# A change to a kernel

A Trainium2 kernel in raw Bass. Each change is traced through the code before it is run; then its result is given, and at the end why.

## The inputs

From the reference program:

~~~python
kernel_name = 'mk_flamingo_gated_d1_seqx_r4_a84ed0'
~~~

The reference program's inputs, by name, type and shape:

~~~text
x: float32 [1, 2048, 256]
ctx_768: float32 [1, 1601, 192]
g_xattn: float32 [1]
g_ffn: float32 [1]
L0_xattn_Wq: float32 [256, 256]
L0_xattn_bq: float32 [256]
L0_xattn_Wk: float32 [192, 256]
L0_xattn_bk: float32 [256]
L0_xattn_Wv: float32 [192, 256]
L0_xattn_bv: float32 [256]
L0_xattn_W1: float32 [256, 512]
L0_xattn_b1: float32 [512]
L0_xattn_W2: float32 [512, 256]
L0_xattn_b2: float32 [256]
L0_ffn_Wg: float32 [256, 16]
L0_ffn_bg: float32 [16]
L0_ffn_w1: float32 [16, 256, 256]
L0_ffn_b1: float32 [16, 1]
L0_ffn_w2: float32 [16, 256, 256]
L0_ffn_b2: float32 [16, 1]
L0_ffn_w3: float32 [16, 256, 256]
L0_ffn_b3: float32 [16, 1]
~~~

## The kernel

This version passes the check below. Parts that the changes do not touch are left out, as marked.

~~~python
import concourse.bass as bass
from concourse import mybir
from contextlib import ExitStack
F32, BF16, U32, I32 = mybir.dt.float32, mybir.dt.bfloat16, mybir.dt.uint32, mybir.dt.int32
ALU, ACT, AX = mybir.AluOpType, mybir.ActivationFunctionType, mybir.AxisListType
T, D, C, S = 2048, 256, 192, 1601
H, DH = 16, 16
FF = 2 * D
EX, TOP = 16, 64
EPS = 1e-5
SCALE = 1.0 / DH ** 0.5
QB = 512
NB = T // QB
HG = 4
NG = H // HG
STEPS = NB * NG
QT = QB // 128
KT = -(-S // 128)
KLAST = S - (KT - 1) * 128
TILES = HG * KT
RING = 3
# ... lines 22 to 24 left out
REST = S - WIDE * 512
# ... lines 26 to 29 left out
PARTS = 3 * DH * 2
LATE_LOADS = 9
HM = 8
CH = C // 2
K_WORDS, Q_WORDS, V_WORDS = HG * S // 2, HG * QB // 2, KT * HG * (DH + 1)
GROUP_WORDS = K_WORDS + Q_WORDS + V_WORDS
EXPERT_WORDS = 2 * D
FIT = [0, 0, 2 * GROUP_WORDS // EXPERT_WORDS, 3 * GROUP_WORDS // EXPERT_WORDS, 3 * EX]
PROJ = ([("k", 0, c, n) for c, n in CHUNKS] + [("k", 1, *CHUNKS[0]), ("q", 0, 0, QB)]
        + [("k", 1, c, n) for c, n in CHUNKS[1:]] + [("q", 1, 0, QB)] + [("q", m, b * QB, QB) for b in range(1, NB) for m in (0, 1)])
NPROJ = len(PROJ)
ON_GPSIMD = [4] + list(range(6, NPROJ))
# ... lines 42 to 49 stand in the diff
TC = 256
NC = (T - QB) // TC
LAST0 = EX * TOP
def offsets():
    p = list(range(128))
    return ([TC * (i % NC) for i in p], [TOP * NC * i for i in p],
            [i % 2 * TOP * EX // 2 + i // 2 - (LAST0 - TOP) for i in p],
            *([T - QB + t * 128 + i for i in p] for t in range(QT)))
# ... lines 58 to 62 left out
def plan(n):
    units = []
    if n >= NG:
        units += MLP_UNITS if n % NG == 0 else LN_UNITS if n % NG == 1 else []
    if n < STEPS - 1:
        units = units + [(NEG_AT, "neg")]
    return sorted(units, key=lambda u: u[0])
def spare_bank_order():
# ... lines 71 to 80 stand in the diff
def ring_bank(j, per_step):
    return 1 if j == per_step - 1 else j % RING
def ring_wait(j, per_step):
    bank = ring_bank(j, per_step)
    before = [k for k in range(j) if ring_bank(k, per_step) == bank]
    if before:
        return before[-1] + 1
    return max(k for k in range(per_step) if ring_bank(k, per_step) == bank) + 1 - per_step
class Step:
    def __init__(self, n0, r=None):
        self.n0, self.r, self.g = n0, r, n0 % NG
    def after(self, k):
        return Step(self.n0 + k, self.r)
# ... lines 94 to 102 stand in the diff
    def halves(self, scale):
        const = self.n0 // 2 * scale
        return const if self.r is None else self.r * (NG // 2 * scale) + const
def wait(eng, sem, value):
    if not isinstance(value, int) or value > 0:
        eng.wait_ge(sem, value)
def run_steps(eng, step):
    for n in range(STEPS):
        step(Step(n))
def row_max_chunks(n0):
    out = []
    for q in range(QT):
        ahead, t = 1 + (q + LEAD) // QT, (q + LEAD) % QT
        if n0 + ahead < STEPS:
            out += [(ahead, t, h, c) for h, c in TILE_CHUNK_KEYS]
    return out
def flamingo(nc, const, x, ctx_t, wq, b_qk, wk, wv, bv, w1, b1, w2, b2, wg, bg, gates, ew, eb, out):
    es = ExitStack()
    with es:
        def sb(name, shape, dt):
            return es.enter_context(nc.sbuf_tensor(name, shape, dt))
        def pb(name, shape, dt):
            return es.enter_context(nc.psum_tensor(name, shape, dt))
        def sem(name):
            return es.enter_context(nc.semaphore(name))
        def dram(name, shape, dt):
            return nc.dram_tensor(name, shape, dt, kind="Internal").ap()
        region = sb("region", [128, 3 * EX * 2 * D], F32)
        k_rows, q_rows, v_cols = [], [], []
        for g in range(NG):
            at = g * GROUP_WORDS
# ... lines 134 to 145 left out
        att_t = xn_t[:, 4 * QB:6 * QB].rearrange("p (k n) -> p k n", k=2)
        xn2_t = xn_t[:, 6 * QB:8 * QB].rearrange("p (k n) -> p k n", k=2)
        ctx_sb = sb("ctx_sb", [128, 2, S], F32)
        logits = ctx_sb[0:EX, :, :].rearrange("p k s -> p (k s)")[:, 0:T]
# ... lines 150 to 157 left out
        wg_sb = sb("wg_sb", [128, 2, EX], F32)
        bg_sb = sb("bg_sb", [EX, 1], F32)
        eb_sb = sb("eb_sb", [128, 3, EX // 2], F32)
        gate_in = sb("gate_in", [128, 2], F32)
        gate = sb("gate", [128, 2], F32)
        eps = sb("eps", [128, 1], F32)
        ident = sb("ident", [128, 128], F32)
        spread = sb("spread", [128, 2, 128], F32)
# ... lines 166 to 171 stand in the diff
        xn2_id = sb("xn2_id", [128, QT * (D + 1)], F32)
        xn2_rows = xn2_id[:, :].rearrange("p (t d) -> p t d", t=QT)
        xn2 = xn2_rows[:, :, 0:D]
        last_id = xn2_id[:, :].bitcast(U32).rearrange("p (t d) -> p t d", t=QT)[:, :, D]
        att_raw = sb("att_raw", [128, 2, QB], F32)
        den = sb("den", [128, H * QB // 128], F32)
        den_inv = sb("den_inv", [128, H * QB // 128], F32)
        rden = sb("rden", [128, QB], F32)
        pv_raw = sb("pv_raw", [128, 2, QB], F32)
# ... lines 181 to 185 left out
        split_own = sb("split_own", [128, 2, 7 * QB // 2], F32)
        def three_parts(buf):
            return buf.bitcast(BF16).rearrange("p (j n) -> p j n", j=3)
        SPLIT = [(buf[:, 0:QB], buf[:, QB:2 * QB], three_parts(buf[:, 2 * QB:7 * QB // 2]))
                 for buf in (p_flat[:, 0:4 * QB], p_flat[:, 4 * QB:8 * QB], split_own[:, 0, :], split_own[:, 1, :])]
        x2_flat, pv_flat = (b[:, :, :].rearrange("p a n -> p (a n)") for b in (x2, pv_raw))
        SPLIT += [(att_raw[:, 0, :], att_raw[:, 1, :], three_parts(pv_flat[:, 0:3 * QB // 2])),
                  (x2_flat[:, 0:QB], x2_flat[:, QB:2 * QB], three_parts(cand_space[:, 0:3 * QB // 2]))]
        q_scr = [dram(f"q_scr{m}", [3, 128, T], BF16) for m in range(2)]
        k_scr = [dram(f"k_scr{m}", [3, 128, S], BF16) for m in range(2)]
        xn2_scr = dram("xn2_scr", [T - QB, D], F32)
        logit_scr = dram("logit_scr", [EX, T - QB], F32)
        cand_scr = dram("cand_scr", [EX * NC, TOP], F32)
# ... lines 199 to 210 stand in the diff
        b2_scaled, x_biased = sem("b2_scaled"), sem("x_biased")
        ln_stat, ln_mean, ln_std, ln_rstd, ln_out = (
            sem("ln_stat"), sem("ln_mean"), sem("ln_std"), sem("ln_rstd"), sem("ln_out"))
        xt_filled, xt_free = sem("xt_filled"), sem("xt_free")
        proj_filled, proj_free, part1_ready = sem("proj_filled"), sem("proj_free"), sem("part1_ready")
        part2_ready = sem("part2_ready")
        split_v, split_g = sem("split_v"), sem("split_g")
        stored = [sem(f"stored{c}") for c in range(NPROJ)]
        k_relaid = [sem(f"k_relaid{g}") for g in range(NG)]
        q_loaded = [sem(f"q_loaded{g}") for g in range(NG)]
        a_filled, a_free, neg_ready = sem("a_filled"), sem("a_free"), sem("neg_ready")
        spare_filled, spare_free = sem("spare_filled"), sem("spare_free")
        neg_split, neg_rows = sem("neg_split"), sem("neg_rows")
        scores_ready, exp_done, pv_done, pv_out = (
            sem("scores_ready"), sem("exp_done"), sem("pv_done"), sem("pv_out"))
# ... lines 226 to 231 stand in the diff
        cand_pos = cand_space[0:EX * NC, TC + TOP:TC + 2 * TOP].bitcast(U32)
        cand_id = cand_space[0:EX * NC, TC + 2 * TOP:TC + 3 * TOP].bitcast(U32)
        cand_e = cand_space[0:EX, TC + 3 * TOP:TC + (3 + NC) * TOP]
        finalists = sb("finalists", [EX, TOP + QB], F32)
        early_pos = sb("early_pos", [EX, TOP], U32)
        top_v = sb("top_v", [EX, TOP], F32)
        top_pos = sb("top_pos", [EX, TOP], U32)
        place = sb("place", [EX, TOP], F32)
        place_tmp = sb("place_tmp", [EX, 2, TOP], F32)
        weight = sb("weight", [EX, TOP], F32)
# ... lines 242 to 247 left out
        token_odd = sb("token_odd", [TOP, PAIRS], U32)
        zeros = sb("zeros", [128, D], F32)
        tok_flat = split_own[:, :, :].rearrange("p a n -> p (a n)")[:, 0:PAIRS * (D + 1)]
# ... lines 251 to 253 left out
        early_ids = sem("early_ids")
# ... lines 255 to 257 left out
        w_in = [sem(f"w_in{l}") for l in range(3)]
        chunk_in, cand_ready, cand_stored, cand_id_stored, cand_e_in = (
            sem("chunk_in"), sem("cand_ready"), sem("cand_stored"), sem("cand_id_stored"), sem("cand_e_in"))
        early_step, early_stored, top_step = sem("early_step"), sem("early_stored"), sem("top_step")
        place_ready, slots_filled, place_in = sem("place_ready"), sem("slots_filled"), sem("place_in")
        sum_ready, weight_ready, weight_in = sem("sum_ready"), sem("weight_ready"), sem("weight_in")
        negtop_ready, top_exp, last_logits = sem("negtop_ready"), sem("top_exp"), sem("last_logits")
        token_in = [sem(f"token_in{a}") for a in range(EX // 2)]
        token_f_ready, odd_filled, odd_ready = sem("token_f_ready"), sem("odd_filled"), sem("odd_ready")
        zeros_ready, odd_zero = sem("zeros_ready"), sem("odd_zero")
        x_gathered = [sem(f"x_gathered{a}") for a in range(EX // 2)]
        t_filled, t_free, l_filled = sem("t_filled"), sem("t_free"), sem("l_filled")
        relu_done, y_ready = sem("relu_done"), sem("y_ready")
        scattered = [sem(f"scattered{h}") for h in range(2)]
        merged = sem("merged")
# ... lines 273 to 279 left out
        block = es.enter_context(nc.Block())
        def part(c, j, n):
            return SPLIT[c % SPLIT_BUFS][2][:, 2 - j if PROJ[c][0] == "k" else j, 0:n]
        NEG_DMAS, ATT_DMAS = 3 * 16, HG * 16
# ... lines 284 to 292 left out
        def _(sp):
# ... lines 294 to 315 left out
            def load_mlp():
# ... lines 317 to 322 left out
                sp.dma_start(wg_sb[:, :, :], wg.rearrange("(k p) o -> p k o", k=2)).then_inc(mlp_in, 16)
                sp.dma_start(bg_sb[:, :], bg).then_inc(mlp_in, 16)
# ... lines 325 to 333 left out
            def relay_k(g):
                m, h0 = g * HG // HM, g * HG % HM
                for c in range(NPROJ):
                    if PROJ[c][:2] == ("k", m):
                        sp.wait_ge(stored[c], 16)
                for row, parts in ((0, 3), (3, 2), (5, 1)):
                    src = k_scr[m][3 - parts:3, :, :].rearrange("j (d h) n -> (j d) h n", h=HM)
                    sp.dma_start(k_rows[g][row * DH:(row + parts) * DH, :, :],
                                 src[:, h0:h0 + HG, :]).then_inc(k_relaid[g], 16)
            def load_q(s):
                m, h0 = s.g * HG // HM, s.g * HG % HM
                for row, parts in ((0, 3), (3, 2), (5, 1)):
                    src = q_scr[m][0:parts, :, :].rearrange("j (d h) n -> (j d) h n", h=HM)
                    sp.dma_start(q_rows[s.g][row * DH:(row + parts) * DH, :, :],
                                 src[:, h0:h0 + HG, bass.ds(s.block(scale=QB), QB)]).then_inc(q_loaded[s.g], 16)
            def put_neg(s):
                for j in range(3):
                    sp.wait_ge(neg_split, s.count(3, j + 1))
                    sp.dma_start(q_rows[s.g][PARTS + j:PARTS + j + 1, :, :].rearrange("p h n -> p (h n)"),
                                 neg_parts[:, j, :]).then_inc(neg_rows, 16)
# ... lines 354 to 366 stand in the diff
                sp.dma_start(rden[0:H, :], den_inv[:, :]).then_inc(rden_ready, 16)
            def store_x2(b):
                wait(sp, spare_free, b.use("w2_1") + 1)
                sp.dma_start(out[bass.ds(b.block(scale=QB), QB), :].rearrange("(t p) d -> p t d", p=128),
                             x2[:, :, :]).then_inc(x2_free, 16)
            def store_xn2(b):
                wait(sp, ln_out, b.block(1, QT) + NB * QT)
                place, rows = ((row_table[LAST0:LAST0 + QB, :], xn2_rows) if b.n0 == STEPS - 1 else
                               (xn2_scr[bass.ds(b.block(scale=QB), QB), :], xn2))
                sp.dma_start(place.rearrange("(t p) d -> p t d", p=128), rows).then_inc(xn2_free, 16)
            def store_logits(b):
                wait(sp, spare_free, b.use("lg") + 1)
                sp.dma_start(logit_scr[:, bass.ds(b.block(scale=QB), QB)],
                             logits[:, bass.ds(b.block(scale=QB), QB)]).then_inc(logit_stored, 16)
# ... lines 381 to 411 left out
            def step(s):
                if s.n0 >= 1:
                    move_attention(s.after(-1))
                if s.n0 == STEPS - 2:
                    sp.wait_ge(logit_stored, 16 * (NB - 1))
# ... lines 417 to 419 left out
                if s.n0 == 1:
                    for c in range(9, NPROJ):
                        sp.wait_ge(stored[c], 16)
                prev = Step(s.n0 - NG, s.r)
                if s.n0 > NG and s.g == 1:
                    store_x2(prev)
                if s.n0 + 2 < STEPS:
# ... lines 427 to 433 stand in the diff
                if s.n0 + 1 < STEPS:
                    put_neg(s.after(1))
            run_steps(sp, step)
            last = Step(STEPS - 1)
            sp.wait_ge(cand_ready, 25)
            sp.dma_start(cand_scr, cand).then_inc(cand_stored, 16)
            sp.dma_start(cand_id_scr.rearrange("(p n) o -> p (n o)", n=TOP), cand_id).then_inc(cand_id_stored, 16)
            sp.wait_ge(cand_stored, 16)
            sp.dma_start(cand_e, cand_scr.rearrange("(e c) n -> e (c n)", e=EX)).then_inc(cand_e_in, 16)
            move_attention(last)
            move_inverses(last)
# ... lines 445 to 450 left out
            store_xn2(last)
            store_x2(last)
        @block.gpsimd
        def _(pool):
            for i, c in enumerate(ON_GPSIMD):
                n = PROJ[c][3]
                full, rest, _ = SPLIT[c % SPLIT_BUFS]
                pool.wait_ge(part1_ready, c + 1)
                pool.tensor_tensor(out=rest[:, 0:n], in0=full[:, 0:n], in1=part(c, 0, n),
                                   op=ALU.subtract).then_inc(split_g, 1)
# ... lines 461 to 472 stand in the diff
                        pool.wait_ge(token_in[a], count)
                    pool.indirect_dma_start(into(a), None, table, bass.IndirectOffsetOnAxis(index[:, a:a + 1], 0),
                                            bounds_check=rows - 1).then_inc(sems[a], 16)
            def id_of(a):
                return token_slot[:, a:a + 1]
# ... lines 478 to 483 left out
            gather(range(PAIRS), id_of, token_in, cand_id_scr, place_slot, EX * NC * TOP, 0)
            pool.wait_ge(xn2_free, 16 * (NB - 1) + 1)
            gather(range(PAIRS), row_of, x_gathered, xn2_scr, token_slot, T - QB, 16)
            pool.tensor_copy(tok_id, token_slot[:, :]).then_inc(early_ids, 1)
            pool.wait_ge(early_stored, 16)
            pool.wait_ge(xn2_free, 16 * NB + 1)
# ... lines 490 to 492 left out
            pool.wait_ge(x2_free, 16 * NB + 1)
# ... lines 494 to 508 left out
            pool.dma_start(out.rearrange("(p t) d -> p (t d)", p=256), odd_sum.rearrange("(p t) d -> p (t d)", p=256),
                           accum_op=ALU.add, max_dma_last_dim=8 * D * 4).then_inc(merged, 16)
            pool.wait_ge(merged, 16)
        @block.scalar
        def _(act):
            act.wait_ge(eps_ready, 1)
            def block_std(b):
                act.wait_ge(ln_mean, QT * (b + 1))
                tiles = slice(b * QT, (b + 1) * QT)
                act.activation(std[:, tiles], moments[:, tiles, 1], ACT.Sqrt, bias=eps[:, :]).then_inc(ln_std, 1)
            def transposed_x(b):
                for k in range(2):
                    act.wait_ge(xt_filled, 2 * b + k + 1)
                    act.activation(xn_tv[:, k, b * QB:(b + 1) * QB], (ps_m if k == 0 else ps_v)[:, :],
                                   ACT.Copy).then_inc(xt_free, 1)
            def projected(c):
# ... lines 525 to 527 left out
                act.wait_ge(proj_filled, fill + 1)
                if c >= SPLIT_BUFS:
                    act.wait_ge(stored[c - SPLIT_BUFS], 16)
                act.activation(full[:, 0:n], ps_s[:, fill % RING, 0:n], ACT.Identity,
                               bias=bqk[:, 0 if kind == "q" else 1, m:m + 1]).then_inc(proj_free, 1)
# ... lines 533 to 538 left out
            def values(v):
                keys = 128 if v < KT - 1 else KLAST
                fill = FILLS.index(("v", v))
                act.wait_ge(proj_filled, fill + 1)
                if v == 0:
                    act.wait_ge(v_ones, NG)
                for g in range(NG):
                    cols = slice(g * HG * DH, (g + 1) * HG * DH)
                    last = act.activation(v_cols[g][0:keys, v, :, 0:DH],
                                          ps_s[0:keys, fill % RING, cols].rearrange("p (h d) -> p h d", h=HG),
                                          ACT.Copy)
                last.then_inc(proj_free, 1)
# ... lines 551 to 573 left out
            for c in range(NPROJ - SPLIT_BUFS, NPROJ):
# ... lines 575 to 577 left out
            def unit(s, name):
                b = Step(s.n0 - NG, s.r)
                ps_m = bank(s, name)
                if name.startswith("w1_"):
                    m = int(name[3])
                    wait(act, spare_filled, b.use(name) + 1)
                    act.activation(hidden[:, m, :], ps_m[:, :], ACT.Relu,
                                   bias=b1_sb[:, m:m + 1]).then_inc(spare_free, 1)
                elif name.startswith("tr"):
                    wait(act, spare_filled, b.use(name) + 1)
                    act.activation(xn2_t[:, int(name[2]), :], ps_m[:, :], ACT.Copy).then_inc(spare_free, 1)
# ... lines 589 to 598 stand in the diff
            def pv_copy(s):
                wait(act, pv_done, s.count(KT, KT))
                if s.n0 >= 2:
                    wait(act, att_moved[s.g % 2], s.halves(ATT_DMAS))
                    wait(act, den_moved[s.g % 2], s.halves(16))
                act.activation(pv_raw[:, s.g % 2, :], ps_v[:, :], ACT.Copy).then_inc(pv_out, 1)
            def step(s):
                units = dict()
                for kt, name in plan(s.n0):
                    units.setdefault(kt, []).append(name)
                for kt in range(KT):
                    keys = 128 if kt < KT - 1 else KLAST
                    for h in range(HG):
                        j = HG * kt + h
                        wait(act, scores_ready, s.count(TILES, j + 1))
                        if h == 0 and s.n0 * KT + kt >= 2:
                            wait(act, pv_done, s.count(KT, kt - 1))
                        act.activation(probs[0:keys, (s.g * KT + kt) % 2, h, :], score_bank(s, j)[0:keys, :], ACT.Exp,
# ... lines 617 to 631 stand in the diff
                unit(past, name)
            act.wait_ge(negtop_ready, 1)
            act.wait_ge(spare_free, len(ORDER))
            act.activation(xn_t[0:EX, 0:T], logits[:, :], ACT.Exp, bias=neg_top,
                           accum_out=exp_sum).then_inc(sum_ready, 1)
            act.wait_ge(place_ready, 2)
            act.activation(weight[:, :], top_v[:, :], ACT.Exp, bias=neg_top).then_inc(top_exp, 1)
            for a, l in RELUS:
                act.wait_ge(l_filled, ITEMS.index((a, l)) + 1)
                act.activation(h_out[:, a, :], ps_l[a % 3][:, 0:D], ACT.Relu,
                               bias=eb_sb[:, l, a:a + 1]).then_inc(relu_done, 1)
# ... lines 643 to 648 stand in the diff
                    dve.bn_stats(stats[:, t0 + t, :], src[:, t, :]).then_inc(ln_stat, 1)
                aggregate(base, t0)
            def aggregate(base, t0=0):
                wait(dve, ln_stat, base + QT)
                if not isinstance(base, int):
                    dve.memset(carrier[:, 0:1], 0.0)
                for t in range(QT):
# ... lines 656 to 662 stand in the diff
                    dve.tensor_scalar(xn2[:, t, :], src[:, t, :], moments[:, t0 + t, 0:1], rstd[:, t0 + t:t0 + t + 1],
                                      ALU.subtract, ALU.mult).then_inc(ln_out, 1)
            def split(c):
                n, i = PROJ[c][3], ON_VECTOR.index(c)
                full, rest, _ = SPLIT[c % SPLIT_BUFS]
                dve.wait_ge(part1_ready, c + 1)
                dve.tensor_tensor(out=rest[:, 0:n], in0=full[:, 0:n], in1=part(c, 0, n),
                                  op=ALU.subtract).then_inc(split_v, 1)
# ... lines 671 to 673 left out
                dve.tensor_tensor(out=part(c, 2, n), in0=rest[:, 0:n], in1=part(c, 1, n),
                                  op=ALU.subtract).then_inc(split_v, 1)
# ... lines 676 to 678 left out
            def x_normal(b):
                if b:
                    dve.wait_ge(xt_filled, 2 * b)
                dve.wait_ge(ln_mean, QT * (b + 1))
                normalise(x_in[:, b * QT:(b + 1) * QT, :], b, QT * b)
            dve.memset(carrier[:, 1:2], 0.0).then_inc(x2_free, 1)
            dve.memset(carrier[:, 2:3], 0.0).then_inc(xn2_free, 1)
            dve.memset(rden[:, :], 0.0).then_inc(rden_zero, 1)
            for g in range(NG):
                dve.memset(v_cols[g][:, :, :, DH:DH + 1], 1.0).then_inc(v_ones, 1)
# ... lines 689 to 707 left out
            def neg_max(s):
                wait(dve, a_free, s.count(ACH, ACH))
                if s.n0 >= 2:
                    wait(dve, spare_filled, Step(s.n0 - 2, s.r).use("neg") + 1)
# ... lines 712 to 714 left out
            def neg_to_parts(s, j):
                if j == 0:
                    wait(dve, spare_filled, s.use("neg") + 1)
                    if s.n0 >= 1:
                        wait(dve, neg_rows, s.count(NEG_DMAS))
                    dve.tensor_copy(neg_parts[:, 0, :], ps_m[0:HG * QT, 0:128]).then_inc(neg_split, 1)
                if j == 1:
                    wait(dve, neg_split, s.count(3, 1))
                    dve.tensor_tensor(out=neg_rest[:, :], in0=ps_m[0:HG * QT, 0:128], in1=neg_parts[:, 0, :],
                                      op=ALU.subtract).then_inc(spare_free, 1)
                if j == 2:
                    wait(dve, spare_free, s.use("neg") + 1)
                    dve.tensor_copy(neg_parts[:, 1, :], neg_rest[:, :]).then_inc(neg_split, 1)
                if j == 3:
                    wait(dve, neg_split, s.count(3, 2))
                    dve.tensor_tensor(out=neg_parts[:, 2, :], in0=neg_rest[:, :], in1=neg_parts[:, 1, :],
                                      op=ALU.subtract).then_inc(neg_split, 1)
            def unit(s, name):
                b = Step(s.n0 - NG, s.r)
                ps_m = bank(s, name)
                if name.startswith("bc"):
                    k = int(name[2])
                    if k == 0:
                        for parity in range(2):
                            wait(dve, att_moved[parity], b.block(1, NG // 2 * ATT_DMAS))
                    wait(dve, spare_filled, b.use(name) + 1)
                    dve.tensor_tensor(out=att_t[:, k, :], in0=ps_m[:, :], in1=att_raw[:, k, :],
                                      op=ALU.mult).then_inc(spare_free, 1)
                elif name.startswith("w2_"):
# ... lines 744 to 749 stand in the diff
                    dve.scalar_tensor_tensor(out=x2[:, tiles, :], in0=ps_m.rearrange("p (t d) -> p t d", t=2),
                                             scalar=gate[:, 0:1],
                                             in1=x_in[:, bass.ds(b.block(scale=QT) + 2 * half, 2), :],
                                             op0=ALU.mult, op1=ALU.add).then_inc(spare_free, 1)
# ... lines 754 to 759 stand in the diff
                if half == 0:
                    wait(dve, ln_out, b.block(0, QT) + NB * QT)
                    wait(dve, ln_mean, b.block(0, QT) + NB * QT)
                for t in (2 * half, 2 * half + 1):
                    dve.bn_stats(stats[:, t, :], x2[:, t, :]).then_inc(ln_stat, 1)
                if half:
                    aggregate(b.block(0, QT) + NB * QT)
            def router_norm(b, half):
                if half == 0:
                    wait(dve, xn2_free, b.block(scale=16) + 1)
                    wait(dve, ln_mean, b.block(1, QT) + NB * QT)
                normalise(x2[:, :, :], b.block() + NB, tiles=range(2 * half, 2 * half + 2))
            def between(s, kt):
                prev = Step(s.n0 - NG, s.r)
                if s.n0 >= NG and s.g == 0 and kt == 2:
                    denominators(prev)
                if s.n0 > NG and s.g == 1:
# ... lines 777 to 784 stand in the diff
            def step(s):
                chunks = row_max_chunks(s.n0)
                neg_from = FIRST_CHUNK[NEG_AT] + HG
                for kt in range(KT):
                    first, after = (min(c, len(chunks)) for c in FIRST_CHUNK[kt:kt + 2])
                    for i in range(first, after):
                        if i == first + HG:
                            between(s, kt)
# ... lines 793 to 798 left out
                    if after - first <= HG:
                        between(s, kt)
                    if kt == NEG_AT and s.n0 == STEPS - 2:
# ... lines 802 to 816 left out
            dve.tensor_scalar(b2_sb[:, :], b2_sb[:, :], gate[:, 0:1], None, ALU.mult).then_inc(b2_scaled, 1)
            dve.tensor_copy(last_id, off[:, 3:3 + QT])
            run_steps(dve, step)
            def top_rounds(values, places, src, done):
                for k in range(TOP // 8):
# ... lines 822 to 826 left out
                    if k == 0 and done is top_step:
                        dve.tensor_scalar(neg_top, top_v[:, 0:1], -1.0, None, ALU.mult).then_inc(negtop_ready, 1)
# ... lines 829 to 831 left out
                dve.wait_ge(done, 3 * TOP // 8)
            dve.wait_ge(chunk_in, 16)
            top_rounds(cand, cand_pos, chunk_logits, cand_ready)
            dve.tensor_scalar(cand_id, cand_pos, off[0:EX * NC, 0:1], None, ALU.add).then_inc(cand_ready, 1)
            dve.wait_ge(cand_e_in, 16)
            top_rounds(finalists[:, 0:TOP], early_pos, cand_e, early_step)
            dve.tensor_scalar(place[:, :], early_pos[:, :], off[0:EX, 1:2], None, ALU.add).then_inc(place_ready, 1)
            dve.wait_ge(slots_filled, 1)
# ... lines 840 to 846 stand in the diff
            for half in range(2):
                router_norm(last, half)
            dve.wait_ge(last_logits, 1)
            top_rounds(top_v, top_pos, finalists[:, :], top_step)
            dve.tensor_scalar(place_tmp[:, 0, :], top_pos[:, :], float(EX // 2 - 1), off[0:EX, 2:3],
                              ALU.mult, ALU.add).then_inc(top_step, 1)
            dve.wait_ge(top_step, 25)
            dve.scalar_tensor_tensor(out=place_tmp[:, 1, :], in0=top_pos[:, :], scalar=float(TOP),
                                     in1=place_tmp[:, 0, :], op0=ALU.is_lt, op1=ALU.mult).then_inc(top_step, 1)
            dve.wait_ge(top_step, 26)
            dve.scalar_tensor_tensor(out=place[:, :], in0=top_pos[:, :], scalar=float(LAST0 - TOP),
                                     in1=place_tmp[:, 1, :], op0=ALU.add, op1=ALU.add).then_inc(place_ready, 1)
# ... lines 859 to 878 left out
            for i, (a, l) in enumerate(ITEMS):
# ... lines 880 to 887 left out
                if l == 2:
                    if a == GROUPS[g][0]:
                        dve.wait_ge(odd_filled, g + 1)
                        dve.tensor_copy(token_odd[:, cols], ps_m[0:TOP, cols]).then_inc(odd_ready, 1)
# ... lines 892 to 894 left out
                    dve.tensor_scalar(y_out[:, a, :], ps_l[a % 3][:, 0:D], eb_sb[:, 2, a:a + 1],
                                      weight_slot[:, a:a + 1], ALU.add, ALU.mult).then_inc(y_ready, 1)
        @block.tensor
        def _(pe):
# ... lines 899 to 901 left out
            def project(c, k):
# ... lines 903 to 908 left out
                if k == 0 and kind == "q":
                    pe.wait_ge(q_in, 16)
                    pe.wait_ge(xt_free, 2 * (c0 // QB) + 2)
                last = pe.matmul(ps_s[:, fill % RING, 0:n], w[0:rows, k, m * 128:(m + 1) * 128],
                                 src[0:rows, k, c0:c0 + n], start=k == 0, stop=k == 1)
                if k:
                    last.then_inc(proj_filled, 1)
            def transpose_x(b, k):
                pe.wait_ge(ln_out, QT * (b + 1))
                if b:
                    pe.wait_ge(xt_free, 2 * b + k - 1)
                for t in range(QT):
                    last = pe.transpose((ps_m if k == 0 else ps_v)[:, t * 128:(t + 1) * 128],
                                        xn2[:, t, k * 128:(k + 1) * 128], ident[:, :])
                last.then_inc(xt_filled, 1)
            def values(v, k):
# ... lines 925 to 930 left out
                last = pe.matmul(ps_s[0:keys, fill % RING, 0:D], ctx_sb[0:rows, k, v * 128:v * 128 + keys],
                                 wv_sb[0:rows, k, :], start=k == 0, stop=k == 1)
                if k:
                    last.then_inc(proj_filled, 1)
            def row_max(s, t, h, c):
                g_local = t * QCHUNKS + TILE_CHUNK_KEYS.index((h, c))
                if g_local == 0:
                    wait(pe, q_loaded[s.g], s.block(1, 3 * 16))
# ... lines 939 to 944 left out
                if h < HG:
                    last = pe.matmul(bank, q_rows[s.g][0:PARTS, h, cols],
                                     k_rows[s.g][0:PARTS, h, c * 512:(c + 1) * 512], start=True, stop=True)
                else:
                    for each in range(HG):
                        last = pe.matmul(bank[:, each * REST:(each + 1) * REST], q_rows[s.g][0:PARTS, each, cols],
                                         k_rows[s.g][0:PARTS, each, WIDE * 512:S], start=True, stop=True)
                last.then_inc(a_filled, 1)
            def transpose_neg(s):
                wait(pe, neg_ready, s.count(1, 1))
                if s.n0:
                    wait(pe, spare_free, s.use("neg"))
                else:
                    pe.wait_ge(xt_free, 2 * NB)
                pe.transpose(ps_m[0:HG * QT, 0:128], negmax[:, s.g % 2, :], ident[:, :]).then_inc(spare_filled, 1)
            def unit(s, name):
                b = Step(s.n0 - NG, s.r)
                ps_m = bank(s, name)
                if name == "neg":
                    return transpose_neg(s.after(1))
# ... lines 965 to 974 stand in the diff
                elif name.startswith("w2_"):
                    for t in range(2):
                        rows = slice((2 * int(name[3]) + t) * 128, (2 * int(name[3]) + t + 1) * 128)
                        for k in range(4):
                            last = pe.matmul(ps_m[:, t * D:(t + 1) * D], hidden[:, k, rows], w2_sb[:, k, :],
                                             start=k == 0, stop=k == 3)
                elif name.startswith("tr"):
                    k = int(name[2])
                    wait(pe, ln_out, b.block(1, QT) + NB * QT)
                    for t in range(QT):
                        last = pe.transpose(ps_m[:, t * 128:(t + 1) * 128], xn2[:, t, k * 128:(k + 1) * 128],
# ... lines 986 to 992 stand in the diff
                wait(pe, exp_done, s.count(TILES, HG * (kt + 1)))
                if kt == 0 and s.n0:
                    wait(pe, pv_out, s.count(1))
                for h in range(HG):
                    last = pe.matmul(ps_v[32 * h:32 * h + DH + 1, :], v_cols[s.g][0:keys, kt, h, :],
                                     probs[0:keys, (s.g * KT + kt) % 2, h, :], start=kt == 0, stop=kt == KT - 1)
                last.then_inc(pv_done, 1)
            def step(s):
                chunks = row_max_chunks(s.n0)
                todo = iter(chunks)
                def next_chunks(count):
                    for _, (ahead, t, h, c) in zip(range(count), todo):
                        row_max(s.after(ahead), t, h, c)
                for kt in range(KT):
                    keys = 128 if kt < KT - 1 else KLAST
                    for h in range(HG):
                        j = HG * kt + h
                        if s.n0 == STEPS - 1 and RING <= j < 2 * RING:
                            wait(pe, a_free, s.count(ACH, ACH))
                        elif s.n0 * TILES + j >= RING:
                            read = j - 2 * RING + 1 if s.n0 == STEPS - 1 and j >= RING else ring_wait(j, TILES)
# ... lines 1014 to 1031 left out
            for what, i, *k in PROLOGUE:
# ... lines 1033 to 1038 left out
                else:
                    q, h, c = i
                    row_max(Step(q // QT), q % QT, h, c)
                    if i == (QT, 0, 2):
                        transpose_neg(Step(0))
            pe.wait_ge(proj_free, NPROJ + KT)
            pe.wait_ge(ones_in, 16 * NG)
            pe.wait_ge(mlp_in, 16 * LATE_LOADS)
            run_steps(pe, step)
            last, past = Step(STEPS - 1), Step(STEPS)
            times_v(last, KT - 1)
            def to_slots(src, col):
                pairs = ident[0:EX, 0:EX].rearrange("p (a h) -> p h a", h=2)
                for h in range(2):
                    last = pe.matmul(slots[h * TOP:(h + 1) * TOP, col:col + EX // 2], src[:, :], pairs[:, h, :],
                                     start=True, stop=True)
                last.then_inc(slots_filled, 1)
            stay_awake(4)
# ... lines 1057 to 1063 stand in the diff
                unit(past, name)
            pe.wait_ge(spare_free, len(ORDER))
            pe.wait_ge(top_step, 15)
            stay_awake(10)
            pe.wait_ge(place_ready, 2)
            to_slots(place, 0)
# ... lines 1070 to 1072 left out
            def transpose_rows(i):
# ... lines 1074 to 1084 left out
                for k in range(2):
                    last = pe.transpose(ps_t[a % 3][:, k * 128:(k + 1) * 128], src[:, k * 128:(k + 1) * 128],
                                        ident[:, :])
                last.then_inc(t_filled, 1)
            transpose_rows(0)
            for i, (a, l) in enumerate(ITEMS):
# ... lines 1091 to 1100 left out
                for k in range(2):
                    for h in range(2):
                        last = pe.matmul(ps_l[a % 3][h * TOP:(h + 1) * TOP, 0:D], h_in[:, a, k, h * TOP:(h + 1) * TOP],
                                         w_exp[:, l, 2 * a + h, k, :], start=k == 0, stop=k == 1)
                last.then_inc(l_filled, 1)
# ... lines 1106 to 1110 left out
def prologue_order():
    def halves(what, i):
        return [(what, i, 0), (what, i, 1)]
    order = sum((halves("proj", c) for c in range(4)), []) + halves("xt", 0) + halves("proj", 4) + halves("proj", 5)
# ... lines 1115 to 1127 left out
def prologue_order_dve():
    order = [u for u in PROLOGUE if u[0] == "max" or u[0] == "xt" and u[1] and not u[2]]
    for b in range(1, NB):
        at = order.index(("xt", b, 0))
        order.insert(max(0, at - 8), order.pop(at))
    return order
PROLOGUE = prologue_order()
# ... lines 1135 to 1185 left out
~~~

## The check

Each version is built for the chip and then run in the instruction-level simulator with its race detector on. The run must end, and the outputs must be finite and agree with the reference within bounds. A version can fail by a data race, a semaphore race, a deadlock, NaN or inf, wrong values, a read of memory that it has not written, or a refusal by the build. The simulator fills memory that was never written with NaN and refuses most reads of bytes that still belong to an earlier tile.

## Change 1, to the kernel above

~~~diff
--- before.py
+++ after.py
@@ -42,8 +42,9 @@
 ON_VECTOR = [c for c in range(NPROJ) if c not in ON_GPSIMD]
 SPLIT_BUFS = 6
 SPREAD = 0.85
-MLP_UNITS = [(4, "bc0"), (5, "bc1"), (6, "w1_0"), (7, "w1_1"), (8, "w1_2"), (9, "w1_3"), (11, "w2_0"), (12, "w2_1")]
-LN_UNITS = [(5, "tr0"), (6, "tr1"), (8, "lg")]
+BC_UNITS = [(0, "bc0"), (0, "bc1")]
+MLP_UNITS = [(6, "w1_0"), (7, "w1_1"), (8, "w1_2"), (9, "w1_3"), (11, "w2_0"), (12, "w2_1")]
+LN_UNITS = [(6, "tr0"), (7, "tr1"), (9, "lg")]
 NEG_AT = 10
 TILE_CHUNKS = [ACH // KT] * KT
 FIRST_CHUNK = [sum(TILE_CHUNKS[:kt]) for kt in range(KT + 1)]
@@ -71,10 +72,9 @@
     order = [("neg", 0)]
     for n in range(STEPS):
         order += [("neg", n + 1) if u == "neg" else (u, n // NG - 1) for _, u in plan(n)]
-    order += [(u, NB - 1) for _, u in MLP_UNITS + LN_UNITS]
+    order += [(u, NB - 1) for _, u in BC_UNITS + MLP_UNITS + LN_UNITS]
     return {key: k for k, key in enumerate(order)}
 ORDER = spare_bank_order()
-USES_PER_BLOCK = NG + len(MLP_UNITS) + len(LN_UNITS)
 def expert_dmas(layer):
     cuts = sorted({4 * k for k in range(3 * EX // 4)} | {f for f in FIT if f < 3 * EX})
     return sum(layer * EX <= c < (layer + 1) * EX for c in cuts)
@@ -94,9 +94,8 @@
     def count(self, per_step, plus=0):
         const = per_step * self.n0 + plus
         return const if self.r is None else self.r * (per_step * NG) + const
-    def use(self, unit):
-        k = ORDER[(unit, self.n0 if unit == "neg" else self.n0 // NG)]
-        return k if self.r is None else self.r * USES_PER_BLOCK + k
+    def use(self, unit, block=None):
+        return ORDER[(unit, self.n0 if unit == "neg" else self.n0 // NG if block is None else block)]
     def block(self, plus=0, scale=1):
         const = (self.n0 // NG + plus) * scale
         return const if self.r is None else self.r * scale + const
@@ -166,6 +165,7 @@
         stats = sb("stats", [128, T // 128, 6], F32)
         moments = sb("moments", [128, T // 128, 2], F32)
         std = sb("std", [128, T // 128], F32)
+        minus_half = sb("minus_half", [128, QT], F32)
         carrier = sb("carrier", [128, 3], F32)
         rstd = sb("rstd", [128, T // 128], F32)
         x2 = sb("x2", [128, QT, D], F32)
@@ -199,12 +199,14 @@
         cand_id_scr = dram("cand_id_scr", [EX * NC * TOP, 1], U32)
         row_table = dram("row_table", [LAST0 + QB, D + 1], F32)
         odd_sum = dram("odd_sum", [T, D], F32)
+        inv_scr = dram("inv_scr", [H, QB], F32)
         ps_s = pb("ps_s", [128, RING, 512], F32)
         ps_a = pb("ps_a", [128, RING, 512], F32)
         ps_v = pb("ps_v", [128, 512], F32)
         ps_m = pb("ps_m", [128, 512], F32)
         ctx_in, q_in, v_in, mlp_in = sem("ctx_in"), sem("q_in"), sem("v_in"), sem("mlp_in")
         x_loaded = [sem(f"x_loaded{b}") for b in range(NB)]
+        half_ready, var_ready = sem("half_ready"), sem("var_ready")
         gates_in, gates_ready = sem("gates_in"), sem("gates_ready")
         eps_ready, ident_in, ones_in, v_ones, rden_zero = (
             sem("eps_ready"), sem("ident_in"), sem("ones_in"), sem("v_ones"), sem("rden_zero"))
@@ -226,6 +228,8 @@
         att_moved, rden_ready = [sem(f"att_moved{i}") for i in range(2)], sem("rden_ready")
         den_moved, den_inverted = [sem(f"den_moved{i}") for i in range(2)], sem("den_inverted")
         logit_stored = sem("logit_stored")
+        inv_stored, inv_spread, att_scaled = sem("inv_stored"), sem("inv_spread"), sem("att_scaled")
+        inv_rows = split_own[:, 0, 0:2 * QB].rearrange("p (k n) -> p k n", k=2)
         x2_free, xn2_free = sem("x2_free"), sem("xn2_free")
         chunk_logits = cand_space[0:EX * NC, 0:TC]
         cand = cand_space[0:EX * NC, TC:TC + TOP]
@@ -354,13 +358,21 @@
             def move_attention(s):
                 wait(sp, pv_out, s.count(1, 1))
                 if s.g == 0 and s.n0 >= NG:
-                    wait(sp, spare_free, Step(s.n0 - NG, s.r).use("bc1") + 1)
+                    sp.wait_ge(att_scaled, 2 * (s.n0 // NG))
                 sp.dma_start(den[s.g * 128 // NG:(s.g + 1) * 128 // NG, :],
                              pv_raw[DH:128:32, s.g % 2, :]).then_inc(den_moved[s.g % 2], 16)
                 for h in range(HG):
                     r0 = (s.g % 2) * HG * DH + h * DH
                     sp.dma_start(att_raw[r0:r0 + DH, s.g // 2, :],
                                  pv_raw[32 * h:32 * h + DH, s.g % 2, :]).then_inc(att_moved[s.g % 2], 16)
+            def spread_inverses(b):
+                wait(sp, den_inverted, b.block(1))
+                wait(sp, att_scaled, b.block(scale=2))
+                sp.dma_start(inv_scr.rearrange("h (c n) -> (h c) n", n=64), den_inv[:, :]).then_inc(inv_stored, 16)
+                sp.wait_ge(inv_stored, b.block(1, 16))
+                for k in range(2):
+                    sp.dma_start(inv_rows[:, k, :], inv_scr[k * HM:(k + 1) * HM, :].rearrange("h (o n) -> h o n", o=1)
+                                 .broadcast_to([HM, DH, QB])).then_inc(inv_spread, 16)
             def move_inverses(b):
                 sp.wait_ge(rden_zero, 1)
                 wait(sp, den_inverted, b.block(1))
@@ -427,7 +439,7 @@
                     wait(sp, scores_ready, s.count(TILES, -TILES))
                     load_q(s.after(2))
                 if s.n0 >= NG and s.g == 0:
-                    move_inverses(prev)
+                    spread_inverses(prev)
                 if s.n0 > NG and s.g == 1:
                     store_xn2(prev)
                     store_logits(prev)
@@ -461,12 +473,42 @@
                 pool.wait_ge(part2_ready, i + 1)
                 pool.tensor_tensor(out=part(c, 2, n), in0=rest[:, 0:n], in1=part(c, 1, n),
                                    op=ALU.subtract).then_inc(split_g, 1)
+            pool.wait_ge(half_ready, 1)
             pool.wait_ge(b2_scaled, 1)
             for t in range(T // 128):
                 if t == 0:
                     pool.wait_ge(ln_out, T // 128)
                 pool.tensor_tensor(out=x_in[:, t, :], in0=x_in[:, t, :], in1=b2_sb[:, :],
                                    op=ALU.add).then_inc(x_biased, 1)
+            def scale_attention(b):
+                pool.wait_ge(inv_spread, 32 * (b + 1))
+                for parity in range(2):
+                    pool.wait_ge(att_moved[parity], NG // 2 * ATT_DMAS * (b + 1))
+                if b:
+                    pool.wait_ge(spare_filled, Step(NG * b).use("w1_3", b - 1) + 1)
+                else:
+                    pool.wait_ge(proj_filled, NPROJ + KT)
+                for k in range(2):
+                    pool.tensor_tensor(out=att_t[:, k, :], in0=inv_rows[:, k, :], in1=att_raw[:, k, :],
+                                       op=ALU.mult).then_inc(att_scaled, 1)
+            def router_norm(b):
+                pool.wait_ge(ln_mean, QT * (NB + b + 1))
+                pool.tensor_scalar(std[:, 0:QT], moments[:, 0:QT, 1], EPS, None, ALU.add).then_inc(var_ready, 1)
+                pool.wait_ge(var_ready, b + 1)
+                pool.tensor_tensor(out=rstd[:, 0:QT], in0=std[:, 0:QT], in1=minus_half[:, :],
+                                   op=ALU.pow).then_inc(ln_rstd, 1)
+                pool.wait_ge(ln_rstd, NB + b + 1)
+                pool.wait_ge(xn2_free, 16 * b + 1)
+                if b:
+                    pool.wait_ge(spare_filled, Step(NG * b).use("tr1", b - 1) + 1)
+                else:
+                    pool.wait_ge(xt_filled, 2 * NB)
+                for t in range(QT):
+                    pool.tensor_scalar(xn2[:, t, :], x2[:, t, :], moments[:, t, 0:1], rstd[:, t:t + 1],
+                                       ALU.subtract, ALU.mult).then_inc(ln_out, 1)
+            for b in range(NB - 1):
+                scale_attention(b)
+                router_norm(b)
             def gather(pairs, into, sems, table, index, rows, count):
                 for a in pairs:
                     if index is token_slot:
@@ -589,10 +631,15 @@
                 elif name == "lg":
                     wait(act, spare_filled, b.use(name) + 1)
                     if s.n0 == STEPS:
-                        act.activation(finalists[:, TOP:TOP + QB], ps_m[0:EX, :], ACT.Identity,
-                                       bias=bg_sb[:, :]).then_inc(last_logits, 1)
-                    act.activation(logits[:, bass.ds(b.block(scale=QB), QB)], ps_m[0:EX, :], ACT.Identity,
-                                   bias=bg_sb[:, :]).then_inc(spare_free, 1)
+                        for t in range(QT):
+                            last = act.activation(finalists[:, TOP + t * 128:TOP + (t + 1) * 128],
+                                                  ps_m[32 * t:32 * t + EX, 0:128], ACT.Identity, bias=bg_sb[:, :])
+                        last.then_inc(last_logits, 1)
+                    for t in range(QT):
+                        at = b.block(scale=QB) + t * 128
+                        last = act.activation(logits[:, at:at + 128], ps_m[32 * t:32 * t + EX, 0:128], ACT.Identity,
+                                              bias=bg_sb[:, :])
+                    last.then_inc(spare_free, 1)
             def router_std(b):
                 wait(act, ln_mean, b.block(1, QT) + NB * QT)
                 act.activation(std[:, 0:QT], moments[:, 0:QT, 1], ACT.Sqrt, bias=eps[:, :]).then_inc(ln_std, 1)
@@ -617,15 +664,13 @@
                                        scale=SCALE).then_inc(exp_done, 1)
                     if kt == 0 and s.n0 >= 1:
                         pv_copy(s.after(-1))
-                    if kt == 2 and s.n0 > NG and s.g == 1:
-                        router_std(Step(s.n0 - NG, s.r))
                     for name in units.get(kt, []):
                         unit(s, name)
             run_steps(act, step)
             last = Step(STEPS - 1)
             pv_copy(last)
             past = Step(STEPS)
-            for _, name in MLP_UNITS:
+            for _, name in BC_UNITS + MLP_UNITS:
                 unit(past, name)
             router_std(last)
             for _, name in LN_UNITS:
@@ -643,6 +688,7 @@
         @block.vector
         def _(dve):
             dve.memset(zeros[:, :], 0.0).then_inc(zeros_ready, 1)
+            dve.memset(minus_half[:, :], -0.5).then_inc(half_ready, 1)
             dve.memset(eps[:, :], EPS).then_inc(eps_ready, 1)
             def moments_of(src, base, t0=0):
                 for t in range(QT):
@@ -656,7 +702,7 @@
                     dve.bn_aggr(moments[:, t0 + t, :], stats[:, t0 + t, :]).then_inc(ln_mean, 1)
             def normalise(src, blocks_before, t0=0, tiles=range(QT)):
                 if 0 in tiles:
-                    wait(dve, ln_std, blocks_before + 1)
+                    wait(dve, ln_std, min(blocks_before, NB) + 1)
                     dve.reciprocal(rstd[:, t0:t0 + QT], std[:, t0:t0 + QT]).then_inc(ln_rstd, 1)
                     wait(dve, ln_rstd, blocks_before + 1)
                 for t in tiles:
@@ -744,6 +790,7 @@
                     half = int(name[3])
                     if half == 0:
                         wait(dve, x2_free, b.block(scale=16) + 1)
+                        wait(dve, ln_out, b.block(0, QT) + NB * QT)
                         dve.wait_ge(x_biased, T // 128)
                     wait(dve, spare_filled, b.use(name) + 1)
                     tiles = slice(2 * half, 2 * half + 2)
@@ -754,6 +801,7 @@
             def denominators(b):
                 for parity in range(2):
                     wait(dve, den_moved[parity], b.block(1, NG // 2 * 16))
+                wait(dve, inv_stored, b.block(scale=16))
                 dve.reciprocal(den_inv[:, :], den[:, :]).then_inc(den_inverted, 1)
             def router_stats(b, half):
                 wait(dve, spare_free, b.use(f"w2_{half}") + 1)
@@ -777,8 +825,6 @@
                     for half in range(2):
                         if kt == half:
                             router_stats(prev, half)
-                        if kt == 3 + half:
-                            router_norm(prev, half)
                 for at, name in plan(s.n0):
                     if at == kt:
                         unit(s, name)
@@ -840,7 +886,7 @@
             dve.tensor_copy(place_slot[:, :], slots[:, 0:EX // 2]).then_inc(place_in, 1)
             last, past = Step(STEPS - 1), Step(STEPS)
             denominators(last)
-            for _, name in MLP_UNITS:
+            for _, name in BC_UNITS + MLP_UNITS:
                 unit(past, name)
                 if name.startswith("w2_"):
                     router_stats(last, int(name[3]))
@@ -965,10 +1011,12 @@
                 wait(pe, spare_free, b.use(name if s.n0 < STEPS else first_of(name)))
                 if name.startswith("bc"):
                     if name == "bc0":
-                        wait(pe, rden_ready, b.block(1, 16))
+                        pe.wait_ge(rden_ready, 16)
                     last = pe.matmul(ps_m[:, :], spread[:, int(name[2]), :], rden[:, :], start=True, stop=True)
                 elif name.startswith("w1_"):
                     m = int(name[3])
+                    if m == 0 and s.n0 < STEPS:
+                        pe.wait_ge(att_scaled, b.block(1, 2))
                     for k in range(2):
                         last = pe.matmul(ps_m[:, :], w1_sb[:, k, m * 128:(m + 1) * 128], att_t[:, k, :],
                                          start=k == 0, stop=k == 1)
@@ -986,7 +1034,9 @@
                                             ident[:, :])
                 elif name == "lg":
                     for k in range(2):
-                        last = pe.matmul(ps_m[0:EX, :], wg_sb[:, k, :], xn2_t[:, k, :], start=k == 0, stop=k == 1)
+                        for t in range(QT):
+                            last = pe.matmul(ps_m[32 * t:32 * t + EX, 0:128], wg_sb[:, k, :],
+                                             xn2_t[:, k, t * 128:(t + 1) * 128], start=k == 0, stop=k == 1)
                 last.then_inc(spare_filled, 1)
             def times_v(s, kt):
                 keys = 128 if kt < KT - 1 else KLAST
@@ -1057,7 +1107,7 @@
             pe.wait_ge(place_ready, 1)
             to_slots(place, 0)
             stay_awake(8)
-            for _, name in MLP_UNITS:
+            for _, name in BC_UNITS + MLP_UNITS:
                 unit(past, name)
             stay_awake(10)
             for _, name in LN_UNITS:
~~~

### Trace

1. Hunks in order.
- Constants: `BC_UNITS` is split off, and the MLP and LN units move to kt 6-12 and 6, 7, 9.
- `ORDER` puts bc only in its tail, `USES_PER_BLOCK` goes, and `use` takes a block.
- New SBUF `minus_half` [128,4], DRAM `inv_scr` [16,512], semaphores half_ready, var_ready, inv_stored, inv_spread, att_scaled, and view `inv_rows` on `split_own[:, 0, 0:2*QB]`.
- SP: `move_attention` waits on att_scaled, and `spread_inverses` replaces `move_inverses` in the steps.
- Pool: `scale_attention` and `router_norm` for blocks 0-2.
- ACT: lg is read in four 32-partition quadrants, and in-step `router_std` is removed.
- DVE: memset, `min(blocks_before, NB)`, ln_out wait in w2_0, inv_stored wait in `denominators`, in-step `router_norm` removed, tail loop over BC then MLP.
- PE: rden_ready 16, att_scaled wait in w1_0, lg as eight matmuls, tail loop.

2. Order of the spare bank. NB=4, NG=4, STEPS=16. neg gives 16 uses. MLP in steps 4, 8, 12 gives 18, LN in 5, 9, 13 gives 9, and the tail 2+6+3=11, so `len(ORDER)`=54. Each use has one spare_filled from PE and one spare_free: DVE for neg, bc and w2, ACT for w1, tr and lg. The tail loops on PE and ACT walk BC, MLP, LN in the order of `ORDER`, and the one on DVE walks BC, MLP. `("bc0", 3)` exists, and bc is asked for nowhere else, since `plan` no longer yields it. `first_of` and `bank` are left out; nothing printed contradicts them.

3. Layout of the inverses. `den` takes 32 partitions per group, each head's 512 values as 8 rows of 64, so row 8h+c. `inv_scr.rearrange("h (c n) -> (h c) n", n=64)` has the same 128 rows. The spread source for k is heads 8k..8k+7, each repeated 16 times, so partition 16h+d. `att_raw` has r0 = (g%2)*64 + 16h at k = g//2. The head for partition r0+d agrees. The SBUF side steps partitions in dim 0 only, and the zero step is on the source, which the Trainium skill's DMA page allows ("A source may repeat").

4. Does `inv_rows` collide with the split buffers? It lies in SPLIT[2], used by c=2, 8, 14. SP waits stored[9..15] at step 1, and `relay_k` waits the k chunks 2 and 8. The store of part 2 comes after the reads of full and rest if it waits for the split, as the k path needs; those store lines are left out. First spread is at step 4. Closed on that. It also overlaps `tok_flat` (8*257=2056 words). The gather into it follows `router_norm(2)`, whose ln_mean 28 depends on w2 of block 2, hence on PE's att_scaled 6, hence on the last Pool read. Closed.

5. Reuse inside spread. b=1: SP waits att_scaled 2, which Pool raises only after inv_spread 32, so the earlier DRAM reads and SBUF reads are over. inv_stored is awaited at 16, 32, 48 and inv_spread at 32, 64, 96, full counts with no later DMA in flight on the same semaphore. `denominators(b)` waits inv_stored 16b before overwriting `den_inv`; for b=3 that is 48, reached by blocks 0-2. `den` is rewritten by `move_attention(4)` only after att_scaled 2, past den_inverted.

6. att_t. Pool's first write waits proj_filled NPROJ+KT, after every projection reading xn_t. b=1 waits spare_filled at w1_3 of block 0 plus one. PE's w1_0 waits 2, 4, 6. Block 3 goes through DVE bc, with rden written once, so `rden_ready` 16 is exact. Its att_t write waits a spare_filled past w1_3 of block 2. att_raw: steps 4, 8, 12 wait att_scaled 2, 4, 6; closed by `sp.wait_ge(att_scaled, 2 * (s.n0 // NG))`.

7. Is there a cycle at step 4? PE stops at kt 6 for att_scaled 2. That needs inv_spread 32, then den_inverted 1, from DVE at kt 2, which needs chunks of kt 0-2 only. SP reaches the spread after `move_attention(3)`, whose pv_out comes from ACT at kt 0 of step 4, and after `load_q(6)`, whose scores are old. `put_neg(5)` follows the spread, and neg is made at kt 10. Pool is free once x_biased reaches 16. No cycle. Step 5: tr0 at kt 6 needs ln_out 20, from Pool after ln_mean 20, from DVE at kt 0-1. `store_logits` waits kt 9, before the kt 10 neg. Step 9: Pool wants xn2_free 17, given by SP's step 5 store. Closed. Step 12-13 repeats with 6, 28 and 33.

8. LayerNorm counts. ln_rstd: DVE 4, Pool 5, 6, 7, DVE 8; the last `normalise` has blocks_before=7 and waits 8. ln_std: ACT 4 plus the one in the tail = 5, and `min(7, 4) + 1` = 5. In the prologue b=0..3 waits 1..4 as before. ln_out: DVE 16, Pool 20, 24, 28, DVE 32. Can increments of two engines race? Pool waits ln_out 16 before adding, and DVE's `router_stats(last, 0)` waits 28 before its own. Values are thus met one way only.

9. Buffers of Pool's norm. `minus_half` is written by DVE before half_ready 1, awaited by Pool. std is awaited by var_ready b+1, rstd by ln_rstd. moments is rewritten only after `router_stats` half 0 waits ln_out 4b+16. x2 is overwritten by w2_0 after the new `wait(dve, ln_out, b.block(0, QT) + NB * QT)`: 16, 20, 24, 28. xn2 waits xn2_free 1, 17, 33 and the transposes: xt_filled 8, then tr1 of the block before. The tail writes of std by ACT and xn2 by DVE come after ln_mean 32 and spare_filled beyond tr1 of block 2. `last_id` sits in column D and is untouched.

10. Legality on Pool. All operands are SBUF fp32, so the no-PSUM rule holds. `ALU.pow` in tensor_tensor computes (var+eps)^-0.5, the right value; whether this engine takes pow, the Trainium skill does not say. The add of eps is its own instruction, awaited.

11. lg. Matmuls write partitions 0, 32, 64, 96 (+16), columns 0:128, loop k outside t. Four groups are open in one bank, each in its own quadrant. The Trainium skill's PSUM page says start clears bits per bank and quadrant, so k=0 at t=1 does not wipe t=0. `times_v` writes by quadrants with the same K. Tokens t*128.. land in logits at `at`, and in finalists at TOP+t*128. ACT reads exactly the written partitions; its increment sits on the last of four, on a strict FIFO engine. The bias is [16,1] from partition 0 with an input at 32t: the two lie in different memories, and each has 16 partitions.

12. Weighing. Counts, layouts and reuse all agree. `minus_half` holds 16 bytes per partition. The riskiest new access is the write of `inv_rows` and then of `tok_flat` over the same words, closed by `sp.wait_ge(stored[c], 16)` and by the chain att_scaled, w1, ln_mean. What remains open is pow on Pool and the left-out helpers. The forecast is a pass.

Verdict before the run: it passes the check (chance of passing: 80 in 100).

### Result

The version passed the check. It also gave the right result on a Trainium2 chip.

## Why change 1 passed

A near version deadlocked:

~~~text
DeadlockException: Deadlock detected!
simulate(): machine quiescent with 54 timeline(s) still parked — deadlock:
  core 0 I-10352: parked on SemWait { wait: SyncWait { sync_type: semaphore, id: 169, ant_name: Some("rden_ready"), wait_mode: sem_ge_imm, wait_value: Some(64), wait_reg: None }, receive_overhead_ns: 29 }
  core 0 I-2938: parked on SemWait { wait: SyncWait { sync_type: semaphore, id: 159, ant_name: Some("spare_filled"), wait_mode: sem_ge_imm, wait_value: Some(46), wait_reg: None }, receive_overhead_ns: 8 }
[cut]
~~~

From that version to this one:

~~~diff
--- before.py
+++ after.py
@@ -1012,5 +1012,5 @@
                 if name.startswith("bc"):
                     if name == "bc0":
-                        wait(pe, rden_ready, b.block(1, 16))
+                        pe.wait_ge(rden_ready, 16)
                     last = pe.matmul(ps_m[:, :], spread[:, int(name[2]), :], rden[:, :], start=True, stop=True)
                 elif name.startswith("w1_"):
~~~

The easiest break was the tail's `bc0`. The change replaces `move_inverses(prev)` in the steps by `spread_inverses(prev)`, so the one printed call left is `move_inverses(last)`. Its DMA, `.then_inc(rden_ready, 16)`, raises the semaphore to 16 once. PE reaches `bc0` only through `unit(past, name)`, and `pe.wait_ge(rden_ready, 16)` asks for exactly that full count.

The near version kept `wait(pe, rden_ready, b.block(1, 16))`. With `past = Step(STEPS)`, b is Step(12), and the value is (3 + 1) * 16 = 64, which the message shows for I-10352. Three of the four increments of 16 no longer exist, so PE stays there. The uses before the tail number 16 + 18 + 9 = 43, so `bc0`, `bc1` and `w1_0` are 43, 44 and 45. The second parked wait, spare_filled 46, is likely ACT waiting for `w1_0`, behind PE.

The rule comes from the code and the message: a wait value must not exceed the increments that remain. The other moved work holds by full-count chains: inv_stored 16, 32, 48, att_scaled 2, 4, 6, and the w2_0 wait on ln_out 16, 20, 24, 28 before x2 is overwritten.

The trace in hindsight. The forecast was right. Step 6 decided the near version's point: "rden written once, so `rden_ready` 16 is exact". Step 1 is false in "the MLP and LN units move to kt 6-12 and 6, 7, 9": the w1 and w2 units keep 6, 7, 8, 9, 11, 12; only bc leaves the steps, and LN moves from 5, 6, 8. The other counts recount correctly, among them 54 uses, ln_rstd 8 and ln_std 5. Step 2 left `first_of` and `bank` open, and step 4 rested on left-out store lines; the pass supports both. Step 10's doubt about pow on Pool is settled by the build, the simulator and the chip run. Step 12 ranked the `inv_rows` overlap as riskiest and did not name the rden_ready count.

To carry over. When a per-block producer is reduced to one call for the last block, recount each wait on its semaphore: a target still computed from the block index, here 64 against one increment of 16, is never met.
